# A change to a kernel

A Trainium2 kernel in raw Bass. Each change is traced through the code before it is run; then its result is given, and at the end why.

## The inputs

The reference program's inputs, by name, type and shape:

~~~text
L0_attn_x: float32 [16, 256, 128]
L0_attn_w_qkv: float32 [384, 128]
L0_attn_b_qkv: float32 [384]
L0_attn_w_o: float32 [128, 128]
L0_attn_b_o: float32 [128]
L0_ffn_Wqkv: float32 [384, 128]
L0_ffn_bqkv: float32 [384]
L0_ffn_Wo: float32 [128, 128]
L0_ffn_bo: float32 [128]
L0_ffn_g1: float32 [128]
L0_ffn_be1: float32 [128]
L0_ffn_g2: float32 [128]
L0_ffn_be2: float32 [128]
L0_ffn_Wg: float32 [8, 128]
L0_ffn_W1: float32 [8, 128, 512]
L0_ffn_b1: float32 [8, 512]
L0_ffn_W2: float32 [8, 512, 128]
L0_ffn_b2: float32 [8, 128]
~~~

## The kernel

This version passes the check below. Parts that the changes do not touch are left out, as marked.

~~~python
from contextlib import ExitStack
import concourse.bass as bass
from concourse import mybir
F32 = mybir.dt.float32
BF16 = mybir.dt.bfloat16
I32 = mybir.dt.int32
ALU = mybir.AluOpType
ACT = mybir.ActivationFunctionType
AX = mybir.AxisListType
P = 128
B1, L1 = 16, 256
H1, C1 = 16, 8
SCALE1 = 1.0 / float(P) ** 0.5
EPS = 1e-5
NT = B1 * L1 // P
# ... lines 16 to 18 left out
LAST = B1 - 1
# ... lines 20 to 22 left out
def first_layer(nc, x, w_qkv, b_qkv, w_o, b_o, ident, identh, minus_half, xs, out, kept, loads2, loaded2):
    with ExitStack() as ctx:
        def sb(name, shape, dt=F32):
            return ctx.enter_context(nc.sbuf_tensor(name, shape, dt))
        def pb(name, shape, dt=F32):
            return ctx.enter_context(nc.psum_tensor(name, shape, dt))
        def sem(name):
            return ctx.enter_context(nc.semaphore(name))
# ... lines 31 to 40 left out
        x_all = sb("x_all", [P, NT, P])
# ... lines 42 to 59 left out
        on = sb("on", [P, 2, P])
# ... lines 61 to 71 left out
        S = {n: sem(n) for n in names}
# ... lines 73 to 78 left out
        turns = {}
# ... lines 80 to 95 left out
        def keys(b, h, rows, cols):
            tile, at, i = place(h)
# ... lines 98 to 103 left out
        def queries(b, h, rows, cols):
            tile, at, _ = place(h)
# ... lines 106 to 108 left out
        def _(pe):
            T = nc.tensor
            def begin(*name):
                bank, before = turns[name]
                pe.wait_ge(S[f"free{bank}"], before)
                return bank
            bank = begin("w")
            pe.wait_ge(S["consts"], 2)
# ... lines 117 to 166 left out
            def scores(b, h):
# ... lines 168 to 171 left out
                elif h < 5:
                    pe.wait_ge(S["a_free"], 16 * B1)
# ... lines 174 to 259 left out
            pe.wait_ge(S["w_ok"], 5)
# ... lines 261 to 279 left out
        def _(dve):
# ... lines 281 to 292 left out
            def keys_in(b):
                bank, before = turns[("k", b)]
                dve.wait_ge(S[f"full{bank}"], before + 1)
# ... lines 296 to 300 left out
                dve.wait_ge(S[f"free{bank}"], before + 1)
                dve.sem_inc(S["k_ok"])
            def residual(b):
                bank, before = turns[("out", b)]
                dve.wait_ge(S[f"full{bank}"], before + 1)
                dve.wait_ge(S["xnb_ok"], b + 1)
                dve.wait_ge(S["x1_ok"], b)
                V.tensor_tensor(out=r1[:, :, :], in0=misc[bank][:, 0:2 * P].rearrange("p (c d) -> p c d", c=2),
                                in1=xnb_all[:, 2 * b:2 * b + 2, :], op=ALU.add).then_inc(S[f"free{bank}"], 1)
            def residual_stats(b):
                bank, before = turns[("out", b)]
                dve.wait_ge(S[f"free{bank}"], before + 1)
                ln_stats(1, b, r1, mv_r)
            def maxima(b, n):
                h = n ^ 2
                dve.wait_ge(S["a_full"], 16 * b + n + 1)
                if n % 8 == 0 and b >= 2:
                    bank, before = turns[("max", b - 2, n // 8)]
                    dve.wait_ge(S[f"full{bank}"], before + 1)
                V.tensor_reduce(nmax[:, b % 2, :, h], psA[:, n % 2, :].rearrange("p (c m) -> p c m", c=2),
                                AX.X, ALU.max, negate=True).then_inc(S["a_free"], 1)
            def normalise(b, hf):
# ... lines 323 to 325 left out
                bank, before = turns[("tokens", b, hf)]
                dve.wait_ge(S[f"full{bank}"], before + 1)
# ... lines 328 to 330 left out
                V.tensor_tensor(out=on[:, :, hf * 64:(hf + 1) * 64].rearrange("p c (k e) -> p c k e", e=C1),
                                in0=o[:, :, :, 0:C1],
                                in1=rden[:, :, :].unsqueeze(3).broadcast_to([P, 2, 8, C1]),
                                op=ALU.mult).then_inc(S[f"free{bank}"], 1)
# ... lines 335 to 355 left out
            for k in range(2):
                V.tensor_copy(wqk[:, k, 0, :].rearrange("p (g r) -> p g r", r=32)[:, :, 0:24]
                              .rearrange("p g (i c) -> p i g c", c=C1),
                              misc[0][:, k * P:k * P + 96].rearrange("p (i g c) -> p i g c", g=4, c=C1)
                              ).then_inc(S["w_ok"], 1)
                V.tensor_copy(wqk[:, k, 1, :].rearrange("p (g r) -> p g r", r=32)[:, :, 0:C1],
                              misc[0][:, k * P + 96:(k + 1) * P].rearrange("p (g c) -> p g c", c=C1)
                              ).then_inc(S["w_ok"], 1)
            V.tensor_copy(wvo[:, :, :].rearrange("p a d -> p (a d)"), misc[0][:, 2 * P:4 * P]).then_inc(S["w_ok"], 1)
            dve.wait_ge(S["w_ok"], 5)
# ... lines 366 to 369 left out
            dve.wait_ge(S["consts"], 2)
            V.tensor_reduce(same32[:, :], ident[:, :].rearrange("p (g r) -> p r g", r=32), AX.X,
                            ALU.add).then_inc(S["m_step"], 1)
            dve.wait_ge(S["m_step"], 1)
            V.tensor_reduce(rows_of[:, :], same32[:, 0:24].rearrange("p (i c) -> p i c", c=C1), AX.X,
                            ALU.add).then_inc(S["m_step"], 1)
            dve.wait_ge(S["m_step"], 2)
            V.tensor_tensor(rows_of[:, :], rows_of[:, :], same32[:, 24:27], ALU.add).then_inc(S["m_step"], 1)
# ... lines 378 to 390 left out
        def _(act):
            A = nc.scalar
            def ready(*name):
                bank, before = turns[name]
                act.wait_ge(S[f"full{bank}"], before + 1)
                return bank
            def turned_x(b):
# ... lines 398 to 401 left out
                A.activation(xnT[:, b % 2, :], misc[bank][:, 0:L1], ACT.Copy).then_inc(S[f"free{bank}"], 1)
# ... lines 403 to 411 left out
            def values_in(b):
                bank = ready("v", b)
                act.wait_ge(S["av_done"], count(4 * (b - SLOTS + 1)))
                A.activation(v32[:, b % SLOTS, :, :, 0:C1],
                             misc[bank][:, 0:2 * P].rearrange("p (a h c) -> p a h c", a=2, c=C1),
                             ACT.Copy).then_inc(S[f"free{bank}"], 1)
                _, before = turns[("v", b)]
                act.wait_ge(S[f"free{bank}"], before + 1)
                act.sem_inc(S["v_ok"])
            def max_rows(b, hf):
                act.wait_ge(S[f"mrow{hf}"], 32 * b)
                bank = ready("max", b, hf)
                A.activation(mT[:, hf, :], misc[bank][0:HALF, 0:L1], ACT.Copy).then_inc(S[f"free{bank}"], 1)
            def out_rows(b, hf):
# ... lines 426 to 428 left out
                A.activation(osb[:, hf, :], psO[:, :], ACT.Copy).then_inc(S["o_ev"], 1)
# ... lines 430 to 435 left out
            def iteration(i):
                here, next_, done = fits(i, 0), fits(i, 1), fits(i, -1)
                for g in range(8):
# ... lines 439 to 455 left out
                    if g == 7 and done:
# ... lines 457 to 459 left out
                        A.activation(onT[:, :], misc[bank][:, 0:L1], ACT.Identity, bias=bv_col[:, :]
# ... lines 461 to 466 left out
                queries_in(b)
                if b == 0:
                    act.wait_ge(S["v_zero"], 2)
                values_in(b)
            act.wait_ge(S["ld_v"], 32)
# ... lines 472 to 477 stand in the diff
            G.memset(ident[:, :], 0.0).then_inc(S["consts"], 1)
            G.memset(brow[:, :, :, :], 0.0).then_inc(S["brow0"], 1)
            pool.wait_ge(S["consts"], 1)
            G.affine_select(out=ident[:, :], in_=ident[:, :], compare_op=ALU.not_equal, fill=1.0, base=0,
                            pattern=[[-1, P]], channel_multiplier=1).then_inc(S["consts"], 1)
# ... lines 483 to 487 left out
            G.memset(minus_half[:, :], -0.5).then_inc(S["consts"], 1)
            G.memset(wqk[:, :, :, :], 0.0).then_inc(S["w_zero"], 1)
            pool.wait_ge(S["consts"], 3)
            def ln_scale(kind, b, mv):
                step = f"ln{kind}_step"
                pool.wait_ge(S[f"aggr{kind}"], b + 1)
                G.tensor_scalar(ve[kind][:, :], mv[:, :, 1], EPS, None, ALU.add).then_inc(S[step], 1)
                G.tensor_scalar(nm[kind][:, :], mv[:, :, 0], -1.0, None, ALU.mult).then_inc(S[step], 1)
# ... lines 496 to 498 left out
            def norm_x(b):
                pool.wait_ge(S["xn_ok"], b)
                ln_scale(0, b, mv_x[:, 2 * b:2 * b + 2, :])
                if b >= 2:
                    bank, before = turns[("xT", b - 2)]
                    pool.wait_ge(S[f"full{bank}"], before + 1)
# ... lines 505 to 508 left out
            def add_bo(b):
                pool.wait_ge(S["xn_ok"], b + 1)
                G.tensor_tensor(xnb_all[:, 2 * b:2 * b + 2, :], xn[:, b % 2, :, :],
                                bo_row[:, :].unsqueeze(1).broadcast_to([P, 2, P]), ALU.add).then_inc(S["xnb_ok"], 1)
            def spread(b):
                pool.wait_ge(S["k_ok"], b + 1)
                pool.wait_ge(S["b_full"], count(16 * (b - SLOTS + 1)))
                G.tensor_tensor(km[:, b % SLOTS, :, :],
                                kraw[:, b % SLOTS, 0, :].unsqueeze(1).broadcast_to([P, 3, L1]),
                                rows_of[:, :].unsqueeze(2).broadcast_to([P, 3, L1]), ALU.mult).then_inc(S["km_ok"], 1)
            def add_attention(b):
# ... lines 520 to 525 left out
                G.tensor_tensor(x_all[:, 2 * b:2 * b + 2, :], nr[:, :, :], x_all[:, 2 * b:2 * b + 2, :],
                                ALU.add).then_inc(S["x1_ok"], 1)
# ... lines 528 to 551 left out
        def _(sp):
# ... lines 553 to 556 left out
            def max_rows(b, hf):
                bank, before = turns[("max", b, hf)]
                sp.wait_ge(S[f"free{bank}"], before + 1)
# ... lines 560 to 563 left out
            def x1_over(b):
                sp.wait_ge(S["x1_ok"], b + 1)
                sp.dma_start(xs[(L1 // 32) * b:(L1 // 32) * (b + 1), :, :].rearrange("p j d -> p (j d)"),
                             x_all[:, 2 * b:2 * b + 2, :].rearrange("p c d -> p (c d)")).then_inc(S["stored"], 16)
            def x1_out(b):
                sp.dma_start(out[b * L1:(b + 1) * L1, :].rearrange("(p c) d -> p c d", p=P),
                             x_all[:, 2 * b:2 * b + 2, :]).then_inc(kept, 16)
            def iteration(i):
                if fits(i, 0):
                    max_rows(i, 1)
                if fits(i, -3):
                    x1_over(i - 3)
                    x1_out(i - 3)
# ... lines 577 to 580 left out
            sp.wait_ge(S["brow0"], 1)
            for k in range(2):
                whole = b_qkv[k * P:(k + 1) * P].rearrange("(o i g c) -> o i g c", o=1, g=4, c=C1)
                to = brow[:, k, :, :].rearrange("p t (g r) -> p t g r", r=32)
                for i in range(3):
                    sp.dma_start(to[:, 0, :, i * C1:(i + 1) * C1], whole[:, i, :, :]).then_inc(S["ld_b"], 16)
                sp.dma_start(to[:, 1, :, 0:C1], whole[:, 3, :, :]).then_inc(S["ld_b"], 16)
            load_x(2)
            sp.dma_start(bv_col[:, :], b_qkv[2 * P:3 * P].rearrange("(p o) -> p o", o=1),
                         allow_slow_non_contiguous=True).then_inc(S["ld_v"], 16)
            sp.dma_start(bo_row[:, :], b_o.partition_broadcast(P)).then_inc(S["ld_v"], 16)
            load_x(3)
            for to, source in loads2:
                sp.dma_start(to, source, allow_slow_non_contiguous=True).then_inc(loaded2, 16)
            max_rows(0, 0)
# ... lines 596 to 602 stand in the diff
S2 = B1
SCALE2 = 1.0 / float(C2) ** 0.5
NSTEP = NT // 2
NE, DF = 8, 512
NS = (B1 * L1 + NE * (P - 1)) // P
REGION = NT * P + P
LAST_ROW = NE * REGION + (NS - NT) * P
YROW = P + 16
NPAD = NE + NS - NT
CHUNK = 8
# ... lines 613 to 626 left out
def second_attention(nc, parameters, loaded2, loads2, ident, identh, minus_half, xs, y_all, logits, w, loaded, loads,
                     y_sorted, slots, slot_i, base, sorting, sent, zeros, pad_i, padded):
    u_nat, wg_nat, u_col, rows = parameters
    with ExitStack() as ctx:
        def sb(name, shape, dt=F32):
            return ctx.enter_context(nc.sbuf_tensor(name, shape, dt))
        def pb(name):
            return ctx.enter_context(nc.psum_tensor(name, [P, 512], F32))
        uT = sb("uT", [P, 4, P])
        wgT = sb("wgT", [P, NE])
        before = sb("before", [P, P])
        every = sb("every", [P, P])
        pref = sb("pref", [P, NE])
# ... lines 640 to 643 left out
        run = [sb(f"run{k}", [P, CHUNK // 2 + CHUNK, NE]) for k in range(2)]
# ... lines 645 to 650 left out
        ends = [sb(f"ends{k}", [P, NE // 2 + NE]) for k in range(2)]
# ... lines 652 to 657 left out
        same = sb("same", [P, 8])
        mask = sb("mask", [P, P], BF16)
# ... lines 660 to 666 left out
        qT2 = sb("qT2", [P, 2, H2, L1])
# ... lines 668 to 683 left out
        psS = [pb("psS0"), pb("psS1")]
        psP = [pb("psP0"), pb("psP1")]
        names = ["passed", "wT_full", "wT_ok", "same_ok", "zeros_ok", "consts", "sorting", "mine_ok",
                 "sums_full", "sums_read", "base_ok", "slots_ok", "pads_ok", "tail", "start_ok", "owner_ok", "rows_ok", "back_ok",
                 "q_zero", "mask_ok", "xst", "xagg", "xstep", "xrs_ok", "xn2_ok", "xnb2_ok", "xy_full", "xy_read",
                 "qk_full", "q_ok", "k_ok", "vo_full", "v2_ok", "r2_ok", "s_full", "m_step", "max_ok", "p_ok",
                 "rd_ok", "pn_ok", "pt_full", "pt_ok", "al_full", "att_ok", "lg_ok", "yst", "yagg", "ystep",
                 "yln_step", "y_ok", "y_kept", "ids_ok", "biases", "b1_full", "b2_full"]
        S = {n: ctx.enter_context(nc.semaphore("l2_" + n)) for n in names}
        def has(t, lag):
            return not isinstance(t, int) or 0 <= t - lag < NSTEP
        def pipeline(iteration):
            def run():
                for t in range(NSTEP + 8):
                    iteration(t, t % 4)
            return run
# ... lines 700 to 702 left out
        @block.tensor
        def _(pe):
            T = nc.tensor
            pe.wait_ge(loaded2, 16 * len(loads2))
            for k in range(4):
                last = T.transpose(psS[0][:, k * P:(k + 1) * P], u_nat[:, k, :], ident[:, :])
# ... lines 709 to 715 stand in the diff
                pe.wait_ge(S["mine_ok"], k + 1)
                pe.wait_ge(S["sums_read"], k)
                flat = mine[:, 0:CHUNKS[k][1], :].rearrange("p j e -> p (j e)")
                T.matmul(psAL[:, SUMS:SUMS + n], before[:, :], flat, start=True, stop=True)
                T.matmul(psAL[:, SUMS + n:SUMS + 2 * n], every[:, :], flat, start=True,
                         stop=True).then_inc(S["sums_full"], 1)
            def iteration(t, m):
                if has(t, 1):
# ... lines 724 to 726 left out
                    for k in range(2):
                        last = T.matmul(psQK[:, k * L1:(k + 1) * L1], uT[:, k, :], xy[:, (m - 1) % 2, 0:L1],
                                        start=True, stop=True)
                    last.then_inc(S["qk_full"], 1)
                if has(t, 1) or has(t, 5):
                    pe.wait_ge(S["v2_ok"], count(min(t - 1, NSTEP) if isinstance(t, int) else t - 1))
                    pe.wait_ge(S["r2_ok"], count(t - 5))
                    if has(t, 1):
                        for c in range(2):
                            last = T.matmul(psVO[:, c * P:(c + 1) * P], xy[:, (m - 1) % 2, c * P:(c + 1) * P],
                                            uT[:, 2, :], start=True, stop=True)
                    if has(t, 5):
                        pe.wait_ge(S["att_ok"], count(t - 4))
                        for c in range(2):
                            last = T.matmul(psVO[:, (2 + c) * P:(3 + c) * P], attT[:, c * P:(c + 1) * P],
                                            uT[:, 3, :], start=True, stop=True)
# ... lines 743 to 748 stand in the diff
                        pe.wait_ge(S["p_ok"], count(8 * (i - 1) + 4 * c + 4))
                        for h in range(H2):
                            at = psS[c][:, h * P:(h + 1) * P]
                            T.matmul(at, identh[:, :], mask[:, :], start=True, stop=False)
                            last = T.matmul(at, qT2[:, n, h, c * P:(c + 1) * P],
                                            kT2[:, n, c * P:(c + 1) * P], start=False, stop=True)
                        last.then_inc(S["s_full"], 1)
                if has(t, 0) or has(t, 7):
                    pe.wait_ge(S["xy_read"], count(t))
                    if has(t, 0):
                        pe.wait_ge(S["xn2_ok"], count(t + 1))
                        for c in range(2):
                            last = T.transpose(psXY[:, c * P:(c + 1) * P], x2n[:, m % 2, c, :], ident[:, :])
                    if has(t, 7):
                        pe.wait_ge(S["y_ok"], count(t - 6))
                        for c in range(2):
                            last = T.transpose(psXY[:, (2 + c) * P:(3 + c) * P], yout[:, (m - 7) % 2, c, :],
                                               ident[:, :])
                    last.then_inc(S["xy_full"], 1)
                if has(t, 4) or has(t, 8):
                    pe.wait_ge(S["att_ok"], count(min(t - 4, NSTEP) if isinstance(t, int) else t - 4))
                    pe.wait_ge(S["lg_ok"], count(t - 8))
                    pe.wait_ge(S["sums_read"], sum(at < t for at in SORT_AT))
# ... lines 772 to 789 left out
                if has(t, 3):
                    i = t - 3
                    for c in range(2):
                        pe.wait_ge(S["pn_ok"], count(2 * i + c + 1))
                        pe.wait_ge(S["pt_ok"], count(2 * (i - 1) + c + 1))
                        for h in range(H2):
                            last = T.transpose(psP[c][:, h * P:(h + 1) * P], prob[:, (m - 3) % 2, c, h, :],
                                               ident[:, :])
# ... lines 798 to 801 left out
            T.transpose(psS[0][:, 0:NE * DF // P], w["b1n"][:, :], ident[0:NE * DF // P, 0:NE * DF // P]
# ... lines 803 to 806 left out
            for e in range(NE):
                to = psS[e // 4][0:1, (e % 4) * P:(e % 4 + 1) * P]
                for f in range(DF // P):
                    last = T.matmul(to, w["b1T"][:, e * 4 + f:e * 4 + f + 1], w["w2"][:, f, e * P:(e + 1) * P],
                                    start=(f == 0), stop=(f == DF // P - 1))
            last.then_inc(S["b2_full"], 1)
# ... lines 813 to 828 stand in the diff
                    V.bn_stats(st_x[:, c, :], xs_flat[:, bass.ds(i * L1 + c * P, P)]).then_inc(S["xst"], 1)
                for c in range(2):
                    dve.wait_ge(S["xst"], count(2 * i + c + 1))
                    dve.sem_inc(S["passed"])
                    last = V.bn_aggr(mv_x[:, c, :], st_x[:, c, :])
                last.then_inc(S["xagg"], 1)
            def apply_x(i, n):
# ... lines 836 to 838 left out
                for c in range(2):
                    last = V.tensor_scalar(x2n[:, n, c, :], xs_flat[:, bass.ds(i * L1 + c * P, P)],
                                           nm_x[:, c:c + 1], rs_x[:, c:c + 1], ALU.add, ALU.mult)
                last.then_inc(S["xn2_ok"], 1)
            def maxima(i, c):
                dve.wait_ge(S["s_full"], count(2 * i + c + 1))
                V.tensor_reduce(nmax2[:, c, :], psS[c][:, :].rearrange("p (h k) -> p h k", h=H2), AX.X,
# ... lines 846 to 848 left out
                V.tensor_scalar(nbias[:, c, :], nmax2[:, c, :], SCALE2, None,
                                ALU.mult).then_inc(S["max_ok"], 1)
            Z = CHUNK // 2
# ... lines 852 to 856 left out
            def mark(k):
# ... lines 858 to 860 left out
                dve.wait_ge(S["consts"], 2)
# ... lines 862 to 870 left out
            def find(k):
# ... lines 872 to 876 left out
                for step in range(steps):
                    a, b = run[step % 2], run[1 - step % 2]
                    sort_step(V.tensor_tensor(b[:, Z:Z + n, :], a[:, Z:Z + n, :],
                                              a[:, Z - 2 ** step:Z + n - 2 ** step, :], ALU.add))
                upto = run[steps % 2]
                V.tensor_tensor(place[:, 0:n, :], psAL[:, SUMS:SUMS + n * NE].rearrange("p (j e) -> p j e", e=NE),
                                upto[:, Z - 1:Z - 1 + n, :], ALU.add).then_inc(S["sums_read"], 1)
                dve.wait_ge(S["sums_read"], k + 1)
                sort_step(V.tensor_tensor(place[:, 0:n, :], place[:, 0:n, :],
                                          base[:, :].unsqueeze(1).broadcast_to([P, n, NE]), ALU.add))
                V.tensor_tensor(base[:, :], base[:, :], upto[:, Z + n - 1, :], ALU.add).then_inc(S["base_ok"], 1)
                sort_step(V.tensor_tensor(place[:, 0:n, :], place[:, 0:n, :], mine[:, 0:n, :], ALU.mult))
                dve.wait_ge(S["base_ok"], k + 1)
                sort_step(V.tensor_reduce(slots[:, first:first + n], place[:, 0:n, :], AX.X, ALU.add))
                V.tensor_copy(slot_i[:, first:first + n], slots[:, first:first + n]).then_inc(S["slots_ok"], 1)
            def finish_y(i, n, t):
                dve.wait_ge(S["yln_step"], 3 * i + 2)
                V.tensor_tensor(yg[:, :, :], yn[:, :, :], rows[:, 1:2, :].broadcast_to([P, 2, P]),
                                ALU.mult).then_inc(S["yln_step"], 1)
                dve.wait_ge(S["yln_step"], 3 * i + 3)
                dve.wait_ge(S["xy_full"], t)
                dve.wait_ge(S["y_kept"], count(i - 1))
                V.tensor_tensor(yout[:, n, :, :], yg[:, :, :], rows[:, 2:3, :].broadcast_to([P, 2, P]),
                                ALU.add).then_inc(S["y_ok"], 1)
            def iteration(t, m):
                if t in SORT_AT:
# ... lines 903 to 908 stand in the diff
                    V.tensor_scalar(kT2[:, (m - 1) % 2, :], psQK[:, L1:2 * L1], u_col[:, 1:2], None,
                                    ALU.add).then_inc(S["k_ok"], 1)
                if has(t, 0):
                    apply_x(t, m % 2)
                if has(t, 3):
                    i, n = t - 3, (m - 3) % 2
                    for c in range(2):
# ... lines 916 to 919 left out
                        V.tensor_tensor(out=prob[:, n, c, :, :], in0=prob[:, n, c, :, :],
                                        in1=rden2[:, c, :].unsqueeze(2).broadcast_to([P, H2, P]),
                                        op=ALU.mult).then_inc(S["pn_ok"], 1)
# ... lines 923 to 926 left out
                if has(t, 7):
# ... lines 928 to 930 left out
                    V.tensor_copy(y_all[:, bass.ds(i * 2, 2), 0:P], yout[:, n, :, :]).then_inc(S["y_kept"], 1)
                if late(t) and has(t, 6):
                    finish_y(t - 6, m % 2, t)
                if has(t, 5):
# ... lines 935 to 940 left out
                    V.tensor_tensor(out=r2[:, n, :, :], in0=psVO[:, L1:2 * L1].rearrange("p (c d) -> p c d", c=2),
                                    in1=y_all[:, bass.ds(i * 2, 2), 0:P], op=ALU.add).then_inc(S["r2_ok"], 1)
# ... lines 943 to 962 left out
            V.tensor_copy(pad_i[:, :], base[:, :]).then_inc(S["pads_ok"], 1)
# ... lines 964 to 977 left out
            V.tensor_scalar(hop[:, :], ends[0][:, Y:], -float(P), float(REGION), ALU.mult, ALU.add)
            for k in range(3):
                a, b = ends[k % 2], ends[1 - k % 2]
                step(V.tensor_tensor(b[:, Y:], a[:, Y:], a[:, Y - 2 ** k:Y + NE - 2 ** k], ALU.add))
            end = ends[1]
            step(V.tensor_tensor(past[:, :, :], end[:, Y:].unsqueeze(1).broadcast_to([P, NS, NE]),
                                 number[:, 0:NS].unsqueeze(2).broadcast_to([P, NS, NE]), ALU.is_le))
            step(V.tensor_tensor(hops[:, :, :], past[:, :, :], hop[:, :].unsqueeze(1).broadcast_to([P, NS, NE]),
                                 ALU.mult))
            step(V.tensor_reduce(row[:, :], hops[:, :, :], AX.X, ALU.add))
            step(V.scalar_tensor_tensor(out=row[:, :], in0=number[:, 0:NS], scalar=float(P), in1=row[:, :],
                                        op0=ALU.mult, op1=ALU.add))
            V.tensor_copy(row_i[:, :], row[:, :]).then_inc(S["rows_ok"], 1)
            step(V.tensor_reduce(owner[:, :], past[:, :, :], AX.X, ALU.add))
            step(V.tensor_scalar(owner[:, :], owner[:, :], float(NE - 1), None, ALU.min))
            V.tensor_scalar(w1_i[:, :], owner[:, :], float(DF), None, ALU.mult).then_inc(S["owner_ok"], 1)
            V.tensor_scalar(w2_i[:, :], owner[:, :], float(P), None, ALU.mult).then_inc(S["owner_ok"], 1)
            V.tensor_scalar(b1_i[:, :], owner[:, :], float(DF // P), None, ALU.mult).then_inc(S["owner_ok"], 1)
            dve.wait_ge(S["b2_full"], 1)
            dve.wait_ge(S["ids_ok"], 3)
            for k in range(2):
                V.tensor_tensor(w["b2p"][0:1, k * 512:(k + 1) * 512], psS[k][0:1, :],
                                w["b2r"][0:1, k * 512:(k + 1) * 512], ALU.add).then_inc(S["biases"], 1)
        @block.scalar
# ... lines 1002 to 1008 stand in the diff
                for h in range(H2):
                    A.activation(prob[:, n, c, h, :], psS[c][:, h * P:(h + 1) * P], ACT.Exp,
                                 bias=nbias[:, c, h:h + 1], scale=SCALE2,
# ... lines 1012 to 1017 stand in the diff
                    for h in range(H2):
                        mine = slice(C2 * h, C2 * h + C2)
                        last = A.activation(qT2[mine, (m - 1) % 2, h, :], psQK[mine, 0:L1], ACT.Identity,
                                            bias=u_col[mine, 0:1])
                    last.then_inc(S["q_ok"], 1)
                if has(t, 4):
                    i = t - 4
                    for c in range(2):
                        act.wait_ge(S["pt_full"], count(2 * i + c + 1))
                        act.wait_ge(S["al_full"], count(i))
                        A.activation(probT[:, c, :], psP[c][:, :], ACT.Copy).then_inc(S["pt_ok"], 1)
                if has(t, 0) or has(t, 7):
                    act.wait_ge(S["xy_full"], count(t + 1))
                    act.wait_ge(S["vo_full"], count(min(t - 1, NSTEP) if isinstance(t, int) else t - 1))
                    act.wait_ge(S["al_full"], count(t - 4))
                    lo, hi = (0 if has(t, 0) else L1), (2 * L1 if has(t, 7) else L1)
                    A.activation(xy[:, m % 2, lo:hi], psXY[:, lo:hi], ACT.Copy).then_inc(S["xy_read"], 1)
                if has(t, 1):
                    act.wait_ge(S["vo_full"], count(t))
                    act.wait_ge(S["al_full"], count(t - 4))
                    A.activation(v2[:, (m - 1) % 4, :, :].rearrange("p c d -> p (c d)"), psVO[:, 0:L1],
                                 ACT.Copy).then_inc(S["v2_ok"], 1)
                if has(t, 2):
                    exponentials(t - 2, m % 2, 0)
                if has(t, 4):
                    act.wait_ge(S["al_full"], count(t - 3))
                    act.wait_ge(S["vo_full"], count(t))
                    A.activation(attT[:, :], psAL[:, 0:L1], ACT.Identity, bias=u_col[:, 2:3]
# ... lines 1046 to 1050 left out
            A.activation(w["b1T"][:, :], psS[0][:, 0:NE * DF // P], ACT.Copy).then_inc(S["biases"], 1)
            A.activation(w["nb1T"][:, :], psS[0][:, 0:NE * DF // P], ACT.Copy, scale=-1.0).then_inc(S["biases"], 1)
            act.wait_ge(S["zeros_ok"], 1)
            act.wait_ge(S["pads_ok"], 1)
            for e in range(0, NE, 2):
                r = act.value_load(pad_i[0:1, e:e + 1], min_val=0, max_val=LAST_ROW - P)
                act.dma_start(y_sorted[bass.ds(r, P), :], zeros[:, e, :]).then_inc(padded, 16)
# ... lines 1058 to 1086 stand in the diff
                G.tensor_scalar(ve[:, :], mv[:, :, 1], EPS, None, ALU.add).then_inc(S[step], 1)
                G.tensor_scalar(nm[:, :], mv[:, :, 0], -1.0, None, ALU.mult).then_inc(S[step], 1)
                pool.wait_ge(S[step], count(2 * i + 2))
                return G.tensor_tensor(rs[:, :], ve[:, :], minus_half[:, :], ALU.pow)
            def ready_x(i, n):
                scale_of("xagg", "xstep", i, mv_x, ve_x, nm_x, rs_x).then_inc(S["xrs_ok"], 1)
            def add_bo(i, n):
                pool.wait_ge(S["xn2_ok"], count(i + 1))
                G.tensor_tensor(y_all[:, bass.ds(i * 2, 2), 0:P], x2n[:, n, :, :],
                                rows[:, 0:1, :].broadcast_to([P, 2, P]), ALU.add).then_inc(S["xnb2_ok"], 1)
            def send(k, first, n):
# ... lines 1098 to 1100 left out
                for j in range(lo + first, lo + first + n):
                    G.indirect_dma_start(y_sorted, bass.IndirectOffsetOnAxis(slot_i[:, j:j + 1], 0), y_all[:, j, :],
                                         None).then_inc(sent, 16)
            def finish_y(i, n, t):
                pool.wait_ge(S["yln_step"], 3 * i + 2)
                G.tensor_tensor(yg[:, :, :], yn[:, :, :], rows[:, 1:2, :].broadcast_to([P, 2, P]),
                                ALU.mult).then_inc(S["yln_step"], 1)
                pool.wait_ge(S["yln_step"], 3 * i + 3)
                pool.wait_ge(S["xy_full"], t)
                pool.wait_ge(S["y_kept"], count(i - 1))
                G.tensor_tensor(yout[:, n, :, :], yg[:, :, :], rows[:, 2:3, :].broadcast_to([P, 2, P]),
                                ALU.add).then_inc(S["y_ok"], 1)
# ... lines 1113 to 1120 stand in the diff
                    for e in range(NE):
                        last = G.memset(start[:, e:e + 1], float(e * REGION))
                    last.then_inc(S["start_ok"], 1)
                if has(t, 6):
                    i, n = t - 6, m % 2
                    if late(t):
# ... lines 1127 to 1130 left out
                    for c in range(2):
                        last = G.tensor_scalar(yn[:, c, :], r2[:, n, c, :], nm_y[:, c:c + 1], rs_y[:, c:c + 1],
                                               ALU.add, ALU.mult)
# ... lines 1134 to 1141 left out
        def _(sp):
            for to, source in loads:
                sp.dma_start(to, source, allow_slow_non_contiguous=True).then_inc(loaded, 16)
            sp.wait_ge(S["zeros_ok"], 1)
            sp.dma_start(y_sorted[NE * REGION:LAST_ROW, :].rearrange("(p n) d -> p (n d)", p=P),
                         zeros[:, NE:, :].rearrange("p n d -> p (n d)")).then_inc(padded, 16)
            sp.wait_ge(S["pads_ok"], 1)
            for e in range(1, NE, 2):
                r = sp.value_load(pad_i[0:1, e:e + 1], min_val=0, max_val=LAST_ROW - P)
                sp.dma_start(y_sorted[bass.ds(r, P), :], zeros[:, e, :]).then_inc(padded, 16)
NF = DF // P
RING = 24
WRING = 8
SIZES = [4] * 8 + [3, 2, 2]
FIRST = [sum(SIZES[:g]) for g in range(len(SIZES))]
GROUPS = len(SIZES)
# ... lines 1158 to 1169 left out
def experts(nc, w, ident, kept, sorting, sent, padded, y_sorted, out):
    with ExitStack() as ctx:
        def sb(name, shape, dt=F32):
            return ctx.enter_context(nc.sbuf_tensor(name, shape, dt))
        def pb(name):
            return [ctx.enter_context(nc.psum_tensor(f"{name}{k}", [P, 512], F32)) for k in range(2)]
# ... lines 1176 to 1180 left out
        z0 = sb("z0", [P, 2, 4, P])
        z1 = sb("z1", [P, 2, 4, P])
        z2 = sb("z2", [P, 2, 4, P])
        wz = sb("wz", [P, WRING, P])
# ... lines 1185 to 1191 left out
        names = ["consts", "t_full", "yT_ok", "own_ok", "h_full", "h_ok", "o_full", "z0_ok", "st0", "st1", "mv0",
                 "mv1", "sd0", "sd1", "inv0", "inv1", "rs0", "rs1", "z1_ok", "z2_step", "z2_ok", "w_ok"]
        names += [f"ys{r}" for r in range(RING)] + [f"put{r}" for r in range(WRING)]
        S = {n: ctx.enter_context(nc.semaphore("ex_" + n)) for n in names}
        w1_i, w2_i, b1_i, row_i = sorting
        def ends(g):
            return FIRST[g] + SIZES[g]
        def group(t):
            return next(g for g in range(GROUPS) if t < ends(g))
        def at(t, lag):
            for g in range(GROUPS):
# ... lines 1203 to 1212 stand in the diff
            T = nc.tensor
            def turn(t):
                pe.wait_ge(S[f"ys{t % RING}"], 16 * (t // RING + 1))
                if t >= 2:
                    pe.wait_ge(S["yT_ok"], t - 1)
                T.transpose(psT[t % 2][:, 0:P], ys[:, t % RING, 0:P], ident[:, :]).then_inc(S["t_full"], 1)
# ... lines 1219 to 1227 left out
            def output(t):
                g = group(t)
                k = t - FIRST[g]
# ... lines 1231 to 1235 left out
                T.matmul(to, w["top"][:, :], w["b2p"][:, bass.ds(e, P)], start=True, stop=False)
# ... lines 1237 to 1250 left out
        def _(dve):
# ... lines 1252 to 1260 left out
            def summed(g):
                n = SIZES[g]
                dve.wait_ge(S["o_full"], ends(g))
                if g >= 2:
                    dve.wait_ge(S["z1_ok"], ends(g - 2))
                V.tensor_tensor(z0[:, g % 2, 0:n, :], psO[g % 2][:, 0:n * P].rearrange("p (k d) -> p k d", d=P),
                                ys[:, FIRST[g] % RING:FIRST[g] % RING + n, 0:P], ALU.add).then_inc(S["z0_ok"], 1)
            def statistics(kind, g, ks, src):
                if ks[0] == 0:
                    dve.wait_ge(S["z0_ok" if kind == 0 else "z2_ok"], g + 1)
                    dve.wait_ge(S[f"mv{kind}"], g)
                for k in ks:
                    V.bn_stats(st[kind][:, k, :], src[:, k, :]).then_inc(S[f"st{kind}"], 1)
            def moments(kind, g):
                dve.wait_ge(S[f"st{kind}"], ends(g))
# ... lines 1276 to 1279 left out
            def scales(kind, g):
                n, s = SIZES[g], g % 2
                dve.wait_ge(S[f"sd{kind}"], g + 1)
                if g >= 2:
                    dve.wait_ge(S["w_ok" if kind else "z1_ok"], ends(g - 2))
                V.reciprocal(rs[kind][:, s, 0:n], sd[kind][:, 0:n]).then_inc(S[f"inv{kind}"], 1)
                dve.wait_ge(S[f"inv{kind}"], g + 1)
                V.scalar_tensor_tensor(out=nb[kind][:, s, 0:n], in0=mv[kind][:, 0:n, 0], scalar=-1.0,
                                       in1=rs[kind][:, s, 0:n], op0=ALU.mult, op1=ALU.mult
                                       ).then_inc(S[f"rs{kind}"], 1)
            def affine(g):
                n = SIZES[g]
                dve.wait_ge(S["z1_ok"], ends(g))
                if g >= 2:
                    dve.wait_ge(S["w_ok"], ends(g - 2))
                V.tensor_tensor(z2[:, g % 2, 0:n, :], z1[:, g % 2, 0:n, :],
                                w["g2r"][:, :].unsqueeze(1).broadcast_to([P, n, P]), ALU.mult
                                ).then_inc(S["z2_step"], 1)
                dve.wait_ge(S["z2_step"], g + 1)
                V.tensor_tensor(z2[:, g % 2, 0:n, :], z2[:, g % 2, 0:n, :],
                                w["be2r"][:, :].unsqueeze(1).broadcast_to([P, n, P]), ALU.add
                                ).then_inc(S["z2_ok"], 1)
            for t in range(STEPS):
                if t < NS:
# ... lines 1304 to 1310 stand in the diff
                    statistics(0, g, range(0, min(2, SIZES[g])), z0[:, g % 2, :, :])
                if (g := at(t, 3)) is not None:
# ... lines 1313 to 1322 stand in the diff
            A = nc.scalar
            def fetch(t):
                e = act.value_load(w1_i[0:1, t:t + 1], min_val=0, max_val=(NE - 1) * DF)
                if t >= 3:
                    act.wait_ge(S["h_full"], t - 2)
                A.activation(own[:, t % 3, :], w["w1"][:, bass.ds(e, DF)], ACT.Copy).then_inc(S["own_ok"], 1)
            def turned(t):
# ... lines 1330 to 1332 left out
                A.activation(yT[:, t % 3, :], psT[t % 2][:, 0:P], ACT.Copy).then_inc(S["yT_ok"], 1)
            def deviation(kind, g):
                n = SIZES[g]
                act.wait_ge(S["consts"], 1)
                act.wait_ge(S[f"mv{kind}"], g + 1)
                act.wait_ge(S[f"inv{kind}"], g)
                A.activation(sd[kind][:, 0:n], mv[kind][:, 0:n, 1], ACT.Sqrt, bias=eps[:, :]
                             ).then_inc(S[f"sd{kind}"], 1)
# ... lines 1341 to 1346 stand in the diff
            turned(1)
            for t in range(STEPS):
# ... lines 1349 to 1368 stand in the diff
            G = nc.gpsimd
            G.memset(eps[:, :], EPS).then_inc(S["consts"], 1)
            def put(t):
                pool.wait_ge(S["w_ok"], t + 1)
                G.indirect_dma_start(out, bass.IndirectOffsetOnAxis(ids[:, t % RING, P:P + 1], 0),
# ... lines 1374 to 1382 stand in the diff
            sp.wait_ge(padded, 16 * (NE + 1))
            for t in range(NS):
                r = sp.value_load(row_i[0:1, t:t + 1], min_val=0, max_val=LAST_ROW - P)
                if t >= RING:
                    before = t - RING
                    sp.wait_ge(S[f"put{before % WRING}"], 16 * (before // WRING + 1))
                sp.dma_start(ys[:, t % RING, :], y_sorted[bass.ds(r, P), :]).then_inc(S[f"ys{t % RING}"], 16)
            for r in range(WRING):
                sp.wait_ge(S[f"put{r}"], 16 * len(range(r, NS, WRING)))
def build_program(nc, a, out):
    with ExitStack() as ctx:
        ident = ctx.enter_context(nc.sbuf_tensor("ident", [P, P], F32))
        identh = ctx.enter_context(nc.sbuf_tensor("identh", [P, P], BF16))
        minus_half = ctx.enter_context(nc.sbuf_tensor("minus_half", [P, 2], F32))
        xs = ctx.enter_context(nc.sbuf_tensor("xs", [P, NT, P], F32))
        y_sorted = nc.dram_tensor("y_sorted", (LAST_ROW, YROW), F32).ap()
        kept = ctx.enter_context(nc.semaphore("kept"))
# ... lines 1400 to 1402 left out
        first_layer(nc, a["x"], a["w_qkv"], a["b_qkv"], a["w_o"], a["b_o"], ident, identh, minus_half, xs, out,
                    kept, loads2, loaded2)
        y_all = ctx.enter_context(nc.sbuf_tensor("y_all", [P, NT, YROW], F32))
# ... lines 1406 to 1408 left out
        base = ctx.enter_context(nc.sbuf_tensor("base", [P, NE], F32))
# ... lines 1410 to 1413 left out
        zeros = ctx.enter_context(nc.sbuf_tensor("zeros", [P, NPAD, YROW], F32))
# ... lines 1415 to 1441 left out
~~~

## The check

Each version is built for the chip and then run in the instruction-level simulator with its race detector on. The run must end, and the outputs must be finite and agree with the reference within bounds. A version can fail by a data race, a semaphore race, a deadlock, NaN or inf, wrong values, a read of memory that it has not written, or a refusal by the build. The simulator fills memory that was never written with NaN and refuses most reads of bytes that still belong to an earlier tile.

## Change 1, to the kernel above

~~~diff
--- before.py
+++ after.py
@@ -472,6 +472,9 @@
             max_rows(0, 0)
             for i in range(LAST + 3):
                 iteration(i)
+            act.wait_ge(S["x1_ok"], B1)
+            act.dma_start(out[LAST * L1:B1 * L1, :].rearrange("(p c) d -> p c d", p=P),
+                          x_all[:, 2 * LAST:2 * B1, :]).then_inc(kept, 16)
         @block.gpsimd
         def _(pool):
             G = nc.gpsimd
@@ -596,7 +599,6 @@
             for i in range(LAST + 3):
                 iteration(i)
             x1_over(LAST)
-            x1_out(LAST)
             sp.wait_ge(S["stored"], 16 * B1)
             sp.wait_ge(kept, 16 * B1)
 H2, C2 = 4, 32
@@ -709,7 +711,6 @@
             last = T.transpose(psS[1][:, 0:NE], wg_nat[:, :], ident[0:NE, 0:NE])
             last.then_inc(S["wT_full"], 1)
             pe.wait_ge(S["wT_ok"], 2)
-            pe.wait_ge(S["mask_ok"], 1)
             def sums(k):
                 n = CHUNKS[k][1] * NE
                 pe.wait_ge(S["consts"], 2)
@@ -743,6 +744,7 @@
                     last.then_inc(S["vo_full"], 1)
                 if has(t, 2):
                     i, n = t - 2, (m - 2) % 2
+                    pe.wait_ge(S["mask_ok"], 1)
                     pe.wait_ge(S["q_ok"], count(i + 1))
                     pe.wait_ge(S["k_ok"], count(i + 1))
                     for c in range(2):
@@ -813,16 +815,14 @@
         @block.vector
         def _(dve):
             V = nc.vector
-            V.tensor_reduce(same[:, :], ident[:, :].rearrange("p (s r) -> p r s", r=8), AX.X,
-                            ALU.add).then_inc(S["same_ok"], 1)
-            dve.wait_ge(S["same_ok"], 1)
-            V.tensor_scalar(mask[:, :].rearrange("p (s r) -> p s r", r=8),
-                            same[:, :].unsqueeze(1).broadcast_to([P, S2, 8]), -1.0, 1e30, ALU.add,
-                            ALU.mult).then_inc(S["mask_ok"], 1)
-            dve.wait_ge(S["wT_full"], 1)
-            V.tensor_copy(uT[:, :, :].rearrange("p k d -> p (k d)"), psS[0][:, :]).then_inc(S["wT_ok"], 1)
-            V.tensor_copy(wgT[:, :], psS[1][:, 0:NE]).then_inc(S["wT_ok"], 1)
             dve.wait_ge(loaded2, 16 * len(loads2))
+            def make_mask():
+                V.tensor_reduce(same[:, :], ident[:, :].rearrange("p (s r) -> p r s", r=8), AX.X,
+                                ALU.add).then_inc(S["same_ok"], 1)
+                dve.wait_ge(S["same_ok"], 1)
+                V.tensor_scalar(mask[:, :].rearrange("p (s r) -> p s r", r=8),
+                                same[:, :].unsqueeze(1).broadcast_to([P, S2, 8]), -1.0, 1e30, ALU.add,
+                                ALU.mult).then_inc(S["mask_ok"], 1)
             def norm_x(i, n):
                 dve.wait_ge(S["xn2_ok"], count(i))
                 for c in range(2):
@@ -903,6 +903,8 @@
                     mark(SORT_AT[t])
                 if has(t, 0):
                     norm_x(t, m % 2)
+                if isinstance(t, int) and t == 0:
+                    make_mask()
                 if has(t, 1):
                     dve.wait_ge(S["qk_full"], count(t))
                     dve.wait_ge(S["s_full"], count(2 * (t - 1) - 2))
@@ -1002,7 +1004,9 @@
         def _(act):
             A = nc.scalar
             act.wait_ge(loaded2, 16 * len(loads2))
-            act.wait_ge(S["q_zero"], 1)
+            act.wait_ge(S["wT_full"], 1)
+            A.activation(uT[:, :, :].rearrange("p k d -> p (k d)"), psS[0][:, :], ACT.Copy).then_inc(S["wT_ok"], 1)
+            A.activation(wgT[:, :], psS[1][:, 0:NE], ACT.Copy).then_inc(S["wT_ok"], 1)
             def exponentials(i, n, c):
                 act.wait_ge(S["max_ok"], count(2 * i + c + 1))
                 act.wait_ge(S["pt_full"], count(2 * (i - 2) + c + 1))
@@ -1012,6 +1016,7 @@
                                  accum_out=den[:, n, c, h:h + 1]).then_inc(S["p_ok"], 1)
             def iteration(t, m):
                 if has(t, 1):
+                    act.wait_ge(S["q_zero"], 1)
                     act.wait_ge(S["qk_full"], count(t))
                     act.wait_ge(S["s_full"], count(2 * (t - 1) - 2))
                     act.wait_ge(S["k_ok"], count(t))
@@ -1058,29 +1063,31 @@
         @block.gpsimd
         def _(pool):
             G = nc.gpsimd
-            G.memset(zeros[:, :, :], 0.0).then_inc(S["ids_ok"], 1)
-            pool.wait_ge(S["ids_ok"], 1)
-            G.iota(zeros[:, :, P:P + 1].bitcast(I32), [[1, NPAD]], base=B1 * L1, channel_multiplier=NPAD
-                   ).then_inc(S["zeros_ok"], 1)
-            G.memset(y_all[:, :, P:], 0.0)
-            G.memset(w["b2p"][:, :], 0.0)
-            G.memset(w["top"][:, :], 0.0).then_inc(S["ids_ok"], 1)
-            pool.wait_ge(S["ids_ok"], 2)
-            G.memset(w["top"][0:1, :], 1.0).then_inc(S["ids_ok"], 1)
-            G.iota(y_all[:, :, P:P + 1].bitcast(I32), [[1, NT]], base=0, channel_multiplier=NT
-                   ).then_inc(S["ids_ok"], 1)
-            pool.wait_ge(S["ids_ok"], 4)
-            for e in range(NE):
-                G.memset(pref[:, e:e + 1], float(NE - e))
-                G.memset(base[:, e:e + 1], float(e * REGION))
-            for k in range(2):
-                G.memset(run[k][:, 0:CHUNK // 2, :], 0.0)
-            G.memset(every[:, :], 1.0).then_inc(S["consts"], 1)
-            pool.wait_ge(S["consts"], 1)
-            G.affine_select(out=before[:, :], in_=every[:, :], compare_op=ALU.is_gt, fill=0.0, base=0,
-                            pattern=[[1, P]], channel_multiplier=-1).then_inc(S["consts"], 1)
-            G.memset(qT2[:, :, :, :], 0.0).then_inc(S["q_zero"], 1)
             pool.wait_ge(loaded2, 16 * len(loads2))
+            def blank_rows():
+                G.memset(zeros[:, :, :], 0.0).then_inc(S["ids_ok"], 1)
+                pool.wait_ge(S["ids_ok"], 1)
+                G.iota(zeros[:, :, P:P + 1].bitcast(I32), [[1, NPAD]], base=B1 * L1, channel_multiplier=NPAD
+                       ).then_inc(S["zeros_ok"], 1)
+            def token_numbers():
+                G.memset(y_all[:, :, P:], 0.0)
+                G.memset(w["b2p"][:, :], 0.0)
+                G.memset(w["top"][:, :], 0.0).then_inc(S["ids_ok"], 1)
+                pool.wait_ge(S["ids_ok"], 2)
+                G.memset(w["top"][0:1, :], 1.0).then_inc(S["ids_ok"], 1)
+                G.iota(y_all[:, :, P:P + 1].bitcast(I32), [[1, NT]], base=0, channel_multiplier=NT
+                       ).then_inc(S["ids_ok"], 1)
+                pool.wait_ge(S["ids_ok"], 4)
+            def sort_constants():
+                for e in range(NE):
+                    G.memset(pref[:, e:e + 1], float(NE - e))
+                    G.memset(base[:, e:e + 1], float(e * REGION))
+                for k in range(2):
+                    G.memset(run[k][:, 0:CHUNK // 2, :], 0.0)
+                G.memset(every[:, :], 1.0).then_inc(S["consts"], 1)
+                pool.wait_ge(S["consts"], 1)
+                G.affine_select(out=before[:, :], in_=every[:, :], compare_op=ALU.is_gt, fill=0.0, base=0,
+                                pattern=[[1, P]], channel_multiplier=-1).then_inc(S["consts"], 1)
             def scale_of(agg, step, i, mv, ve, nm, rs):
                 pool.wait_ge(S[agg], count(i + 1))
                 pool.sem_inc(S["passed"])
@@ -1113,8 +1120,12 @@
             def iteration(t, m):
                 if has(t, 0):
                     ready_x(t, m % 2)
+                if isinstance(t, int) and t == 0:
+                    G.memset(qT2[:, :, :, :], 0.0).then_inc(S["q_zero"], 1)
                 if has(t, 0):
                     add_bo(t, m % 2)
+                if isinstance(t, int) and 1 <= t <= 3:
+                    (blank_rows, token_numbers, sort_constants)[t - 1]()
                 if isinstance(t, int) and t == 17:
                     for k in range(40):
                         G.memset(number[:, k:k + 1], float(k))
@@ -1203,10 +1214,7 @@
                 if t == ends(g) - 1 + lag:
                     return g
             return None
-        def members(t, lag):
-            turns = [(g, t - (ends(g) - 1 + lag)) for g in range(GROUPS)]
-            return [(g, k) for g, k in turns if 0 <= k < SIZES[g]]
-        STEPS = NS + 14
+        STEPS = NS + 11
         block = ctx.enter_context(nc.Block())
         @block.tensor
         def _(pe):
@@ -1304,7 +1312,7 @@
                     relu(t)
                 if (g := at(t, 4)) is not None:
                     scales(0, g)
-                if (g := at(t, 10)) is not None:
+                if (g := at(t, 9)) is not None:
                     scales(1, g)
                 if (g := at(t, 2)) is not None:
                     summed(g)
@@ -1313,10 +1321,13 @@
                     if SIZES[g] > 2:
                         statistics(0, g, range(2, SIZES[g]), z0[:, g % 2, :, :])
                     moments(0, g)
+                if (g := at(t, 5)) is not None:
+                    affine(g)
+                if (g := at(t, 7)) is not None:
+                    statistics(1, g, range(0, min(2, SIZES[g])), z2[:, g % 2, :, :])
                 if (g := at(t, 8)) is not None:
-                    affine(g)
-                if (g := at(t, 9)) is not None:
-                    statistics(1, g, range(SIZES[g]), z2[:, g % 2, :, :])
+                    if SIZES[g] > 2:
+                        statistics(1, g, range(2, SIZES[g]), z2[:, g % 2, :, :])
                     moments(1, g)
         @block.scalar
         def _(act):
@@ -1341,6 +1352,19 @@
             def apply(kind, g, k, to, src):
                 return A.activation(to, src, ACT.Identity, bias=nb[kind][:, g % 2, k:k + 1],
                                     scale=rs[kind][:, g % 2, k:k + 1])
+            def first_norm(g):
+                act.wait_ge(S["rs0"], g + 1)
+                if g >= 2:
+                    act.wait_ge(S["z2_step"], g - 1)
+                for k in range(SIZES[g]):
+                    apply(0, g, k, z1[:, g % 2, k, :], z0[:, g % 2, k, :]).then_inc(S["z1_ok"], 1)
+            def second_norm(g, ks):
+                for k in ks:
+                    n = FIRST[g] + k
+                    act.wait_ge(S["rs1"], g + 1)
+                    if n >= WRING:
+                        act.wait_ge(S[f"put{n % WRING}"], 16 * (n // WRING))
+                    apply(1, g, k, wz[:, n % WRING, :], z2[:, g % 2, k, :]).then_inc(S["w_ok"], 1)
             fetch(0)
             turned(0)
             fetch(1)
@@ -1349,20 +1373,15 @@
                 if t + 2 < NS:
                     fetch(t + 2)
                     turned(t + 2)
-                for g, k in members(t, 4):
-                    act.wait_ge(S["rs0"], g + 1)
-                    if g >= 2:
-                        act.wait_ge(S["z2_step"], g - 1)
-                    apply(0, g, k, z1[:, g % 2, k, :], z0[:, g % 2, k, :]).then_inc(S["z1_ok"], 1)
-                for g, k in members(t, 10):
-                    n = FIRST[g] + k
-                    act.wait_ge(S["rs1"], g + 1)
-                    if n >= WRING:
-                        act.wait_ge(S[f"put{n % WRING}"], 16 * (n // WRING))
-                    apply(1, g, k, wz[:, n % WRING, :], z2[:, g % 2, k, :]).then_inc(S["w_ok"], 1)
+                if (g := at(t, 4)) is not None:
+                    first_norm(g)
+                if (g := at(t, 9)) is not None:
+                    second_norm(g, range(0, min(2, SIZES[g])))
+                if (g := at(t, 10)) is not None:
+                    second_norm(g, range(2, SIZES[g]))
                 if (g := at(t, 3)) is not None:
                     deviation(0, g)
-                if (g := at(t, 9)) is not None:
+                if (g := at(t, 8)) is not None:
                     deviation(1, g)
         @block.gpsimd
         def _(pool):
@@ -1374,9 +1393,8 @@
                                      wz[:, t % WRING, :], None, compute_op=ALU.add
                                      ).then_inc(S[f"put{t % WRING}"], 16)
             pool.wait_ge(kept, 16 * B1)
-            for t in range(STEPS):
-                for g, k in members(t, 11):
-                    put(FIRST[g] + k)
+            for t in range(NS):
+                put(t)
         @block.sync
         def _(sp):
             sp.wait_ge(sent, 16 * NT)
~~~

### Trace

1. Hunks in order.
 - Layer 1 scalar: after its loop, waits `x1_ok` at B1 and DMAs the last block of `x_all` to `out`, incrementing `kept`. Sync: `x1_out(LAST)` removed.
 - Layer 2 tensor: the `mask_ok` wait moves from the top to `has(t, 2)`.
 - Layer 2 vector: the `uT`/`wgT` copies out of psS0/psS1 leave. The mask becomes `make_mask()`, run at t = 0 after `norm_x`.
 - Layer 2 scalar: takes the two copies (`wT_full`, `wT_ok`). The `q_zero` wait moves to `has(t, 1)`.
 - Layer 2 gpsimd: constants split into three functions run at t = 1, 2, 3. The `qT2` memset runs at t = 0.
 - Experts: `members` removed, STEPS = NS+11. Second-norm lags change: affine 8 to 5, stats 9 to 7/8, moments 9 to 8, deviation 9 to 8, scales 10 to 9, apply 10+ to 9/10. First norm becomes a burst at lag 4. `put` is a plain loop.

2. Layer 1 `kept`. Sync runs `x1_out(i - 3)` for i up to LAST+2 = 17, so blocks 0..14 give 15 x 16 = 240. Scalar adds 16, making 256 = `16 * B1`. Could the shared semaphore be met early? The Trainium skill's DMA page says two DMAs in flight can fill each other's count, but here the printed waits ask for the whole total, which needs every increment. `act.wait_ge(S["x1_ok"], B1)` needs the gpsimd add of block 15; by then scalar's loop has been issued in full, so nothing that add needs sits behind the wait. The slice `2 * LAST:2 * B1` is 30:32, two rows of P, matching 256 rows of `out`. A DMA from the scalar queue is allowed. Sync still waits `kept` before the layer ends, so `x_all` is not reused under the read.

3. Copies of uT and wgT on scalar. PE transposes into psS0 and psS1, increments `wT_full` on the last, then waits `wT_ok` at 2. Scalar waits `wT_full`, reads 512 columns and then NE columns, with one increment each: 2. PE next writes psS at t = 2, behind that wait. In the printed lines vector touches psS only after `s_full`, so no two engines share the bank. Sources are fp32 PSUM and the destination is SBUF: legal for scalar. `uT` and `wgT` are read by PE in the printed lines, behind `wT_ok`.

4. Mask. Removed wait: PE at the top. Readers of `mask` are the identity matmuls at t - 2, now behind `pe.wait_ge(S["mask_ok"], 1)`. Vector at t = 0: `norm_x(0)` waits `xn2_ok` at 0, then `make_mask` waits only its own `same_ok`, then `apply_x`. PE at t = 0 and 1 needs no mask. No cycle. `same` to `mask` is ordered by `same_ok`.

5. `qT2`. gpsimd t = 0: `ready_x(0)` waits `xagg` at 1, from `norm_x(0)`; then the memset; then `add_bo(0)` waits `xn2_ok` 1, from `apply_x(0)`. Scalar's first write of `qT2` is in the `has(t, 1)` block, behind `q_zero`. PE reads it after `q_ok`. The zero quarters are therefore written before use.

6. Constants. Increments of `ids_ok`: blank_rows 1; token_numbers 2, 3, 4, in the old order, all from gpsimd. `consts` goes 1, 2 as before. Could a consumer at t <= 3 stall for gpsimd's t = 3? `mark` waits `consts` 2 inside `if t in SORT_AT`; SORT_AT is in left-out lines. Sorting consumes logits, whose stage carries lag 8 (`lg_ok` counted at t - 8), so a mark at t <= 3 would have no logits. PE's sums additionally wait `mine_ok` and `consts`. `zeros_ok` is waited by sync after its loads and by scalar at the end; neither feeds gpsimd t = 1.

7. `y_all[:, :, P:]` memset now comes after `add_bo(0..2)`. Does it wipe data? `add_bo` writes columns 0:P, the memset P:144; disjoint. Vector's first printed read of `y_all` is at t = 5, after `apply_x(3)`, whose scale comes from gpsimd `ready_x(3)`, issued after `pool.wait_ge(S["ids_ok"], 4)`. Even under an interval view of the rows, that read is ordered. The `send` DMAs come from gpsimd itself, after that wait. `b2p` is written by vector behind `ids_ok` 3; its memset precedes the one carrying 2.

8. Experts counts. NS = 5112 // 128 = 39; sizes sum to 39; ends are 4, 8, ..., 32, 35, 37, 39. With e = end - 1, the largest lag is 10: t = 48 < 50. All stages run.

9. Group 0 (e = 3): summed t5, moments0 t6, deviation0 t6, scales0 t7, first_norm t7, affine t8, stats1 t10/t11, deviation1 t11, scales1 t12, second_norm t12/t13. Each cross wait is met by the same or an earlier step: `first_norm` needs `rs0`, issued early in vector's t7. `deviation(1)` follows vector's moments of t11, and vector waits for `sd1` only at t12.
 Middle g = 4 (e = 19): affine t24 needs `w_ok` 12, from g = 2 (e = 11) by t21.

10. The short tail. Affine(g) waits `w_ok` at ends(g-2). g = 9 (e = 36) at t41 needs 32: g = 7's k = 2, 3 at scalar t41, with `rs1` 8 from vector t40. g = 10 (e = 38) at t43 needs 35: g = 8's k = 2, at scalar t44, one step later. Is that a cycle? Scalar t43 runs only second_norm(8, 0..1), needing `rs1` 9 from `scales(1, 8)`, which vector issues at t43 before affine. Its other lags at t43 (e = 39, 33, 40, 35) match no group. Scalar t44 then does k = 2, waiting for put slot 34 % 8 = 2 at 64, i.e. put(26), long fed. It closes without needing vector past affine(10).

11. Other tail waits. scales(1, 10) at t47 needs `w_ok` 35 (t44). scales(1, 9) at t45 needs 32 (t41). deviation(1, 10) at t46 needs `inv1` 10, from scales(1, 9) at t45. first_norm(10) at t42 needs `z2_step` 9, affine(8) at t39. summed(10) at t40 needs `z1_ok` 35, scalar t38.

12. Buffers.
 - `z1[g%2]`: guarded by `z2_step` g-1.
 - `z2[g%2]`, `rs`/`nb[1]`: guarded by `w_ok` ends(g-2), a full count as the second apply part increments too.
 - `st1`: the first stats call waits `mv1` at g; moments waits `st1` at ends(g), covering both parts.
 - `mv1`: moments(1, g+1) comes at e+10 at the earliest, after scales(1, g) at e+9; the wait inside moments is left out.

 Order of n: part two of g at e+10, part one of g+1 at e+11 or later, so `w_ok` = n+1 holds. Groups of two give an empty `range(2, 2)`.

13. `put`: gpsimd waits `w_ok` t+1 in order. Scalar waits for put(n-8), which depends only on w_ok n-7. Sync waits for put(t-24), which scalar supplies by about step t-11.

14. No fault stands. The riskiest new order is affine(10) waiting one scalar step ahead; it is closed by `scales(1, g)` standing before `affine(g)` in vector's loop. Residual doubt lies in SORT_AT and the left-out waits. The forecast is a pass.

Verdict before the run: it passes the check (chance of passing: 87 in 100).

### Result

The version passed the check.

## Why change 1 passed

A near version failed with a data race:

~~~text
RaceCondition: Single-core race (core 0)
WRITE(zeros) without proper synchronization with prior op READ(x_all) that updates kept to 208, but this WRITE only waited on kept >= 0. The prior op is SDMA packets on HWDGE queue of SP (qSPDynamicHW) engines 0,1,2,3,4,5,6,7,8,9,10,11,12,13,14,15 (#112 on engine 0).
Prior Instruction I-5735 :  SP DMACopy out=[dt.float32@out_set+393216:[[256, 128], [1, 256]]] in=[dt.float32@x_all_set+3072:[[4096, 128], [1, 256]]] queue=qSPDynamicHW mode=Copy oob_is_err=True cce_op=AluOpType.bypass single_packet=False ant_dge_precooked=True  update:S[kept]+=16
[cut]
~~~

From that version to this one:

~~~diff
--- before.py
+++ after.py
@@ -473,4 +473,7 @@
             for i in range(LAST + 3):
                 iteration(i)
+            act.wait_ge(S["x1_ok"], B1)
+            act.dma_start(out[LAST * L1:B1 * L1, :].rearrange("(p c) d -> p c d", p=P),
+                          x_all[:, 2 * LAST:2 * B1, :]).then_inc(kept, 16)
         @block.gpsimd
         def _(pool):
@@ -597,6 +600,6 @@
                 iteration(i)
             x1_over(LAST)
-            x1_out(LAST)
             sp.wait_ge(S["stored"], 16 * B1)
+            sp.wait_ge(kept, 16 * B1)
 H2, C2 = 4, 32
 S2 = B1
~~~

The place most easily broken is the hand-over of SBUF from the first layer to the second. `x_all` is allocated inside `first_layer`'s `ExitStack`, so its bytes can serve later buffers, and the message shows that `zeros` takes some of them. The output DMAs still read `x_all` while they are in flight.

`sp.wait_ge(kept, 16 * B1)` at the end of sync's stream holds the layer open. Sync's loop issues blocks 0 to 14, worth 15 x 16 = 240, and the new scalar DMA adds 16. The wait for 256 is therefore met only when all sixteen reads have completed. The race-free run shows that this orders gpsimd too; the code of the block's end is not printed.

The near version lacks that wait. Its message names block 12: `x_all` offset 3072 is 12 x 256, and `kept` reaches 13 x 16 = 208. The WRITE to `zeros` had waited only for `kept >= 0`. `sp.wait_ge(S["stored"], 16 * B1)` covers the stores to `xs`, not these. `pool.wait_ge(kept, 16 * B1)` in `experts` comes after the write.

The deciding rule comes from the message and agrees with the Trainium skill's DMA page: the full completion count shows that a DMA is done, and its issue does not, nor here does `stored`, the semaphore of other DMAs.

On a chip. No chip run of this version is shown, and a pass in the simulator leaves that open.

The trace in hindsight. The forecast was right. Step 2 decided it: it counted 240 + 16 = 256 and closed reuse of `x_all` with sync's wait on `kept`, though that the layer's end holds gpsimd was assumed.

Step 3 is false twice. "`uT` and `wgT` are read by PE in the printed lines": only `uT` is; no printed line reads `wgT`. "vector touches psS only after `s_full`": it also reads `psS[k][0:1, :]` after `b2_full`.

Step 6 rested on the left-out values of `SORT_AT`, and step 12 left the wait inside `moments` unseen. The pass settles both for this build in the simulator, along with the tail order of step 10.

To carry over. When a buffer's output DMA moves to another queue or its wait moves, check that the full completion count, with every issuer's share in it, is still waited for before the buffer's scope ends and the next layer writes those bytes.
